# A change to a kernel

A Trainium2 kernel in raw Bass. Each change is traced through the code before it is run; then its result is given, and at the end why.

## The inputs

The reference program's inputs, by name, type and shape:

~~~text
L0_attn_x: float32 [1, 8192, 512]
L0_attn_Wq: float32 [512, 512]
L0_attn_Wk: float32 [512, 512]
L0_attn_Wv: float32 [512, 512]
L0_attn_Wf1: float32 [512, 32]
L0_attn_Wf2: float32 [32, 512]
L0_attn_Wg: float32 [512, 16]
L0_attn_Wo1: float32 [512, 32]
L0_attn_Wo2: float32 [32, 512]
L0_attn_ln_w: float32 [512]
L0_attn_Wout: float32 [512, 512]
L0_ffn_kernel: bfloat16 [512, 512]
L0_ffn_input_scale: float32 [1]
L0_ffn_kernel_scale: float32 [1]
L0_ffn_bias: bfloat16 [512]
~~~

## The kernel

This version passes the check below. Parts that the changes do not touch are left out, as marked.

~~~python
import concourse.bass as bass
from concourse import mybir
from contextlib import ExitStack
F32 = mybir.dt.float32
BF16 = mybir.dt.bfloat16
U32 = mybir.dt.uint32
ALU = mybir.AluOpType
ACT = mybir.ActivationFunctionType
P = 128
T = 8192
D = 512
KD = D // P
HD = 32
H = D // HD
NG = D // P
HG = H // NG
CH = 16
SUB = CH // 2
MI = 2 * CH
NCH = T // CH
BT = 512
QT = 2048
# ... lines 23 to 37 left out
LN_EPS = 1e-5
# ... lines 39 to 41 left out
class Count:
    def __init__(self, sem, per):
        self.sem, self.per = sem, per
    def at(self, n, c):
        return n * self.per + c
class Chain:
    def __init__(self, eng, sem, n, per):
        self.eng, self.sem, self.n, self.per, self.c = eng, sem, n, per, 0
    def tick(self, ins):
        self.c += 1
        ins.then_inc(self.sem, 1)
        return self.c
    def wait(self, c=None):
        self.eng.wait_ge(self.sem, self.n * self.per + (self.c if c is None else c) + 1)
    def link(self, ins):
        self.tick(ins)
        self.wait()
    def end(self):
        assert self.c == self.per, (self.c, self.per)
class Semaphores(list):
# ... lines 62 to 64 left out
    def prime(self, nc):
        with nc.Block() as block:
            @block.gpsimd
            def _(pool):
                for s in self:
                    pool.sem_inc(s, 1)
# ... lines 71 to 73 left out
def settle(eng, passed):
    eng.sem_inc(passed, 1)
def program(nc, x_d, Wq_d, Wk_d, Wv_d, Wf1_d, Wf2_d, Wg_d, Wo1_d, Wo2_d, lnw_d, Wout_d,
# ... lines 77 to 86 left out
    with ExitStack() as top:
# ... lines 88 to 93 left out
        for has_q, q0, q1 in ((False, 0, 2), (True, 2, NQ)):
            phase(project, consts, scratch, x_r, out_r, Wq_d, Wk_d, Wv_d, Wf1_d, Wf2_d, Wg_d,
                  kern_d, sin_d, sk_d, bias_d, has_q, q0, q1)
# ... lines 97 to 99 left out
def make_constants(nc, top):
    ident = top.enter_context(nc.sbuf_tensor("ident", [P, P], F32))
    ones_bd = top.enter_context(nc.sbuf_tensor("ones_bd", [P, HG, HD], F32))
    spread = top.enter_context(nc.sbuf_tensor("spread", [H, NG, HG, HD], F32))
    made = top.enter_context(nc.semaphore("consts_made"))
    with nc.Block() as block:
        @block.gpsimd
        def _(pool):
            pool.memset(ident[:], 0.0).then_inc(made, 1)
            pool.memset(ones_bd[:], 1.0).then_inc(made, 1)
            pool.memset(spread[:], 0.0).then_inc(made, 1)
# ... lines 111 to 115 left out
            pool.affine_select(out=spread[:], in_=spread[:], compare_op=ALU.not_equal, fill=-1.0,
# ... lines 117 to 122 left out
    return dict(ident=ident, ones_bd=ones_bd, spread=spread)
EXP_BITS = 0x7F800000
FP8_MIN = 2.0 ** -6
FP8_MAGIC = 1.5 * 2.0 ** 20
def project(nc, sems, ctx, consts, scratch, x_r, out_r, Wq_d, Wk_d, Wv_d, Wf1_d, Wf2_d, Wg_d,
            kern_d, sin_d, sk_d, bias_d, has_q, q0, q1):
    tag = "pq" if has_q else "p"
    def sb(name, shape, dt=F32):
        return ctx.enter_context(nc.sbuf_tensor(f"{tag}_{name}", shape, dt))
    def sem(name):
        return sems.new(nc, f"{tag}_{name}")
    NT = BT // P
    NB = QT // BT
    ident, ones_bd, spread = consts["ident"], consts["ones_bd"], consts["spread"]
    wk, wv = sb("wk", [P, KD, D]), sb("wv", [P, KD, D])
    wq = sb("wq", [P, KD, D]) if has_q else None
    wf1, wf2, wg = sb("wf1", [P, KD, HD]), sb("wf2", [HD, D]), sb("wg", [P, KD, H])
    kraw, kq = sb("kraw", [P, KD, D], BF16), sb("kq", [P, KD, D], BF16)
    bias = sb("bias", [P, D], BF16)
# ... lines 142 to 144 left out
    x = sb("x", [P, 2, NT, D])
    xn = sb("xn", [P, NT, D])
    xnT = sb("xnT", [P, 2, KD, BT])
    st, mv = sb("st", [P, NT, 6]), sb("mv", [P, NT, 2])
    ve, lnv, rs, nt = sb("ve", [P, NT]), sb("lnv", [P, NT]), sb("rs", [P, NT]), sb("nt", [P, NT])
    vq, cq = sb("vq", [P, KD, BT]), sb("cq", [P, KD, BT])
    xb, xq = sb("xb", [P, KD, BT], BF16), sb("xq", [P, KD, BT], BF16)
    f1 = sb("f1", [HD, BT])
    yg, bg, beta = sb("yg", [H, BT]), sb("bg", [H, BT]), sb("beta", [H, BT])
    kr, k2, kn, av = (sb(n, [P, NG, BT]) for n in ("kr", "k2", "kn", "av"))
    vt, z, lz = (sb(n, [P, NG, BT]) for n in ("vt", "z", "lz"))
    qt = sb("qt", [P, NG, BT]) if has_q else None
    kss = sb("kss", [P, NG, BT])
    yb = sb("yb", [P, NT, D], BF16)
    yo = sb("yo", [P, NT, D])
# ... lines 160 to 162 left out
    JA = 4 + 2 + 4 + 4 + (4 if has_q else 0) + 4
    JD = 12
    NLOAD = 11 if has_q else 10
    loaded = sem("weights_loaded")
    x_in = [sem(f"x_in{b}") for b in range(2)]
    setup = sem("setup")
    kern_ready = sem("kern_ready")
    act_psum = Count(sem("act_psum_full"), JA)
    act_free = Count(sem("act_psum_free"), JA)
    dve_psum = Count(sem("dve_psum_full"), JD)
    dve_free = Count(sem("dve_psum_free"), JD)
    var_ready = Count(sem("var_ready"), 1)
    rs_raw = Count(sem("rs_raw"), 1)
    xn_ready = Count(sem("xn_ready"), NT)
    xnT_ready = Count(sem("xnT_ready"), 1)
    v_scaled = Count(sem("v_scaled"), 1)
    cq_ready = Count(sem("magic_ready"), 1)
    xq_ready = Count(sem("xq_ready"), 1)
    k_sq = Count(sem("k_squared"), 1)
    kss_ready = Count(sem("k_sumsq_ready"), 1)
    rn_ready = Count(sem("k_rnorm_ready"), 1)
    kn_ready = Count(sem("kn_ready"), 1)
    z_ready = Count(sem("z_ready"), 1)
    lz_ready = Count(sem("log_z_ready"), 1)
    lf_ready = Count(sem("lf_ready"), 1)
    bln_ready = Count(sem("beta_log_ready"), 1)
    blm_ready = Count(sem("beta_arg_ready"), 1)
    beta_ready = Count(sem("beta_ready"), 1)
    a_ready = Count(sem("a_ready"), 1)
    silu_k = Count(sem("silu_k_ready"), 1)
    silu_v = Count(sem("silu_v_ready"), 1)
    silu_q = Count(sem("silu_q_ready"), 1)
    yb_ready = Count(sem("ffn_ready"), NT)
# ... lines 196 to 202 stand in the diff
    sems.prime(nc)
    with nc.Block() as block:
        def store_block(sp, i, s):
            n = i * NB + s
            it = (i + q0) * NG
            cols = slice(s * BT, (s + 1) * BT)
            sp.wait_ge(silu_v.sem, silu_v.at(n, 1) + 1)
            settle(sp, passed_sp)
            sp.dma_start(scratch["src"][bass.ds(it, NG), :, 2, cols].rearrange("g p t -> p g t"), vt[:]).then_inc(stored_v, 16)
            if has_q:
                sp.wait_ge(silu_q.sem, silu_q.at(n, 1) + 1)
                settle(sp, passed_sp)
                sp.dma_start(scratch["src"][bass.ds(it, NG), :, 4, cols].rearrange("g p t -> p g t"), qt[:]).then_inc(stored_q, 16)
            sp.wait_ge(lf_ready.sem, lf_ready.at(n, 1) + 1)
            settle(sp, passed_sp)
            sp.dma_start(scratch["src"][bass.ds(it, NG), :, 3, cols].rearrange("g p t -> p g t"), z[:]).then_inc(stored_lf, 16)
            sp.wait_ge(kn_ready.sem, kn_ready.at(n, 1) + 1)
            settle(sp, passed_sp)
            sp.dma_start(scratch["src"][bass.ds(it, NG), :, 0, cols].rearrange("g p t -> p g t"), kn[:]).then_inc(stored_k, 16)
            sp.wait_ge(a_ready.sem, a_ready.at(n, 1) + 1)
            settle(sp, passed_sp)
            sp.dma_start(scratch["src"][bass.ds(it, NG), :, 1, cols].rearrange("g p t -> p g t"), av[:]).then_inc(stored_a, 16)
            sp.wait_ge(yo_ready.sem, yo_ready.at(n, 2 * NT) + 1)
            settle(sp, passed_sp)
            row = (i * NB + (q0 * NB + s)) * BT
            sp.dma_start(out_r[bass.ds(row, BT), :].rearrange("(j p) d -> p j d", p=P), yo[:]).then_inc(stored_y, 16)
        @block.sync
        def _(sp):
            for dst, src in ((wk, Wk_d), (wv, Wv_d), (wf1, Wf1_d), (wg, Wg_d), (kraw, kern_d)) \
                    + (((wq, Wq_d),) if has_q else ()):
                sp.dma_start(dst[:], src.rearrange("(k p) n -> p k n", p=P)).then_inc(loaded, 16)
            sp.dma_start(wf2[:], Wf2_d).then_inc(loaded, 16)
            sp.dma_start(bias[:], bias_d.rearrange("(a n) -> a n", a=1).to_broadcast([P, D])).then_inc(loaded, 16)
# ... lines 236 to 238 left out
            with sp.Fori(0, turns) as i:
                for s in range(NB):
                    n = i * NB + s
                    sp.wait_ge(yo_ready.sem, n * NT + 1)
                    settle(sp, passed_sp)
                    row = (i * NB + (q0 * NB + s)) * BT
                    sp.dma_start(x[:, s % 2, :, :],
                                 x_r[bass.ds(row, BT), :].rearrange("(j p) d -> p j d", p=P)).then_inc(x_in[s % 2], 16)
                    if s > 0:
                        store_block(sp, i, s - 1)
                store_block(sp, i, NB - 1)
            for sm in (stored_y, stored_k, stored_a, stored_v, stored_lf) + ((stored_q,) if has_q else ()):
                sp.wait_ge(sm, 16 * turns * NB + 1)
        @block.gpsimd
        def _(pool):
            pool.sem_inc(yo_ready.sem, NT)
            with pool.Fori(0, turns) as i:
                for s in range(NB):
                    n = i * NB + s
                    b = s % 2
                    ch = Chain(pool, pool_self, n, 2 + NT)
                    pool.wait_ge(xnT_ready.sem, xnT_ready.at(n, 1) + 1)
                    if s == 0:
                        pool.wait_ge(kern_ready, 1 + 1)
                    pool.wait_ge(yb_ready.sem, n * NT + 1)
                    settle(pool, passed_pool)
                    ch.link(pool.tensor_copy(xb[:], xnT[:, b]))
                    settle(pool, passed_pool)
                    pool.tensor_scalar(vq[:], xb[:], rsc[:, 0:1], None, ALU.mult).then_inc(v_scaled.sem, 1)
                    pool.wait_ge(cq_ready.sem, cq_ready.at(n, 1) + 1)
                    ch.link(pool.tensor_tensor(vq[:], vq[:], cq[:], ALU.add))
                    pool.tensor_tensor(xq[:], vq[:], cq[:], ALU.subtract).then_inc(xq_ready.sem, 1)
                    pool.wait_ge(silu_k.sem, silu_k.at(n, 1) + 1)
                    pool.tensor_tensor(k2[:], kr[:], kr[:], ALU.mult).then_inc(k_sq.sem, 1)
                    pool.wait_ge(rn_ready.sem, rn_ready.at(n, 1) + 1)
                    pool.wait_ge(stored_k, n * 16 + 1)
                    pool.wait_ge(a_ready.sem, n + 1)
                    pool.tensor_tensor(kn[:], kr[:], kss[:], ALU.mult).then_inc(kn_ready.sem, 1)
                    pool.wait_ge(stored_y, n * 16 + 1)
                    for j in range(NT):
                        pool.wait_ge(yb_ready.sem, yb_ready.at(n, j + 1) + 1)
                        ch.link(pool.tensor_tensor(yb[:, j], yb[:, j], bias[:], ALU.add))
                        pool.tensor_tensor(yo[:, j], yb[:, j], x[:, b, j], ALU.add).then_inc(yo_ready.sem, 1)
                    ch.end()
        @block.scalar
# ... lines 284 to 304 stand in the diff
                    act.wait_ge(act_free.sem, act_free.at(n, job[0] + 3) + 1)
                    act.sem_inc(xnT_ready.sem, 1)
# ... lines 307 to 312 stand in the diff
                        take(kr[:, g, :], ACT.Silu)
                    act.wait_ge(act_free.sem, act_free.at(n, job[0] + 3) + 1)
                    act.sem_inc(silu_k.sem, 1)
                    act.wait_ge(stored_v, n * 16 + 1)
                    for g in range(NG):
                        take(vt[:, g, :], ACT.Silu)
                    act.wait_ge(act_free.sem, act_free.at(n, job[0] + 3) + 1)
                    act.sem_inc(silu_v.sem, 1)
                    if has_q:
                        act.wait_ge(stored_q, n * 16 + 1)
                        for g in range(NG):
# ... lines 324 to 339 stand in the diff
                    act.wait_ge(yo_ready.sem, n * NT + NT + 1)
                    for j in range(NT):
                        act.wait_ge(act_psum.sem, act_psum.at(n, job[0] + 1) + 1)
                        act.activation(yb[:, j, :], psA[(s * JA + job[0]) % 4][:], ACT.Identity, scale=osc[:])\
                           .then_inc(act_free.sem, 1)
                        job[0] += 1
                        act.wait_ge(act_free.sem, act_free.at(n, job[0] + 3) + 1)
                        act.sem_inc(yb_ready.sem, 1)
                    assert job[0] == JA
                    ch.end()
        @block.vector
        def _(dve):
            ns = [0]
            def slink(ins):
                ns[0] += 1
                ins.then_inc(kern_steps, 1)
                dve.wait_ge(kern_steps, ns[0] + 1)
            dve.sem_inc(dve_free.sem, 3)
            dve.wait_ge(loaded, NLOAD * 16 + 1)
            slink(dve.memset(nscale[:], NBIAS))
            slink(dve.reciprocal(rsc[:, 0:1], scal[:, 0:1]))
            slink(dve.reciprocal(rsc[:, 1:2], scal[:, 1:2]))
            slink(dve.tensor_tensor(osc[:], scal[:, 0:1], scal[:, 1:2], ALU.mult))
            dve.sem_inc(setup, 1)
            wtmp = vq[:]
            slink(dve.tensor_scalar(wtmp, kraw[:], rsc[:, 1:2], None, ALU.mult))
            slink(dve.tensor_scalar(cq[:].bitcast(U32), wtmp.bitcast(U32), EXP_BITS, None, ALU.bitwise_and))
            slink(dve.tensor_scalar(cq[:], cq[:], FP8_MIN, FP8_MAGIC, ALU.max, ALU.mult))
# ... lines 368 to 407 stand in the diff
                    dve.wait_ge(dve_free.sem, dve_free.at(n, 4 + 3) + 1)
                    dve.sem_inc(z_ready.sem, 1)
                    dve.wait_ge(bln_ready.sem, bln_ready.at(n, 1) + 1)
                    dve.scalar_tensor_tensor(out=yg[:], in0=yg[:], scalar=0.0, in1=bg[:], op0=ALU.min,
                                             op1=ALU.subtract).then_inc(blm_ready.sem, 1)
# ... lines 413 to 423 stand in the diff
                        dve.tensor_tensor(av[:, g, :], bank()[:], kn[:, g, :], ALU.mult).then_inc(dve_free.sem, 1)
                    dve.wait_ge(dve_free.sem, dve_free.at(n, 12 + 3) + 1)
                    dve.sem_inc(a_ready.sem, 1)
                    ch.end()
        @block.tensor
        def _(pe):
            pe.wait_ge(loaded, NLOAD * 16 + 1)
            pe.wait_ge(kern_ready, 1 + 1)
            with pe.Fori(0, turns) as i:
                for s in range(NB):
                    n = i * NB + s
                    b = s % 2
                    ja, jd = [0], [0]
                    def bank_a():
                        pe.wait_ge(act_free.sem, act_free.at(n, ja[0]) + 1)
                        ja[0] += 1
                        return psA[(s * JA + ja[0] - 1) % 4]
                    def bank_d():
                        pe.wait_ge(dve_free.sem, dve_free.at(n, jd[0]) + 1)
                        jd[0] += 1
                        return psD[(s * JD + jd[0] - 1) % 4]
                    pe.wait_ge(xn_ready.sem, xn_ready.at(n, NT) + 1)
                    for kd in range(KD):
                        ps = bank_a()
                        for j in range(NT):
                            last = nc.tensor.transpose(ps[:, j * P:(j + 1) * P], xn[:, j, kd * P:(kd + 1) * P], ident[:])
                        last.then_inc(act_psum.sem, 1)
                    pe.wait_ge(xnT_ready.sem, xnT_ready.at(n, 1) + 1)
                    def product(ps, w, rows):
                        for kd in range(KD):
                            last = nc.tensor.matmul(ps[0:rows, :], w(kd), xnT[:, b, kd, :],
                                                    start=(kd == 0), stop=(kd == KD - 1))
# ... lines 456 to 477 stand in the diff
                        ps = bank_a()
                        for kd in range(KD):
# ... lines 480 to 485 stand in the diff
def chunks(nc, sems, ctx, consts, scratch):
    def sb(name, shape, dt=F32):
        return ctx.enter_context(nc.sbuf_tensor(f"c_{name}", shape, dt))
    def sem(name):
        return sems.new(nc, f"c_{name}")
    ident = consts["ident"]
    RG = PU // RC
    NS = PT // SUB
    W = PU * MI
    NB = 3
    src = sb("src", [P, NB, NSRC, PT])
    keep = sb("keep", [P, NS, SUB])
    g8 = sb("g8", [P, PT])
    gm = sb("gm", [P, 2, PT, 2])
    dm, he = sb("dm", [P, 2, W]), sb("he", [P, 2, W])
    en, ff = sb("en", [P, PT, 2]), sb("ff", [P, PT, 2])
    LQ = MI + CH
    LQS = LQ + CH + SUB
    NMOV = 96
    lqx = sb("lqx", [P, 2, (PU + 1) * LQS])
    lqv = lqx[:].rearrange("p b (u x) -> p b u x", x=LQS)[:, :, 0:PU]
    lq, lq8 = lqv[:, :, :, 0:LQ], lqv[:, :, :, LQ:LQS]
    rr = sb("rr", [P, 2, MI, 2, PU])
    l0, re = sb("l0", [P, PU, MI]), sb("re", [P, PU, MI])
    vm = sb("vm", [P, PT, 2])
# ... lines 511 to 526 left out
    def ps(name, banks):
        return ctx.enter_context(nc.psum_tensor(f"c_{name}", [P, banks * 512], F32))
    psD, psC = ([ps(f"{m}{i}", n) for i in range(2)] for m, n in (("psD", 2), ("psC", 1)))
    psL = psC
    psW = ps("psW", 2)
# ... lines 532 to 540 left out
    x_in = [sem(f"pieces_in{b}") for b in range(NB)]
# ... lines 542 to 555 left out
    passed_sp, passed_dve = sem("passed_sp"), sem("passed_dve")
# ... lines 557 to 565 left out
    def run(eng, body):
        for a, b, has_q in turns(body):
            with eng.Fori(a, b) as i:
                body(i, has_q, True, True, True)
        body(ITEMS, True, False, True, True)
        body(ITEMS + 1, True, False, False, True)
    def loads(i, p):
        b = p % NB
        return i * len(range(b, NP, NB)) + p // NB + 1
    def freed(i, p):
        return i * NP + (p - NB + 1 if p >= NB else max(range(p, NP, NB)) - NP + 1)
    def solve_rounds(eng, ch, tmp, h0, h1, first, last):
        nh = h1 - h0
        tlh = tl[:].rearrange("p s h r -> p h s r")
        for r in range(first, last):
# ... lines 581 to 584 left out
            ch.link(eng.tensor_tensor(t, col, row, ALU.mult))
            acc = tlh[:, h0:h1, r + 1:MI, 0:r]
            ch.link(eng.tensor_tensor(acc, acc, t, ALU.add))
    with nc.Block() as block:
        @block.sync
        def _(sp):
            def load(i, p, has_q):
                sp.wait_ge(src_free, freed(i, p) + 2 + 1)
                settle(sp, passed_sp)
                ns = NSRC if has_q else NSRC - 1
                sp.dma_start(src[:, p % NB, 0:ns, :], scratch["src"][bass.ds(i, 1), :, 0:ns, p * PT:(p + 1) * PT]
                             .rearrange("a p m t -> p (a m) t")).then_inc(x_in[p % NB], 16)
            def bd_right(i, p):
                j = i * NP + p
                sp.wait_ge(rows_l, j + 1 + 1)
                settle(sp, passed_sp)
                sp.wait_ge(prods, j + 1 + 1)
                settle(sp, passed_sp)
# ... lines 603 to 605 left out
            def out_right(i, p, has_q):
                j = i * NP + p
                sp.wait_ge(tm_ready, j + 1 + 1)
                settle(sp, passed_sp)
                sp.dma_start(scratch["lv"][bass.ds(i, 1), :, p, :].rearrange("a p x -> p (a x)"),
                             lv[:, p % 2].rearrange("p u m d -> p (u m d)")).then_inc(store1[p % 2], 16)
                if has_q:
                    sp.wait_ge(aq_free, (i - NOQ) * NP + p + 2 + 1)
                    settle(sp, passed_sp)
                rw = RW if has_q else RQ0
                sp.dma_start(scratch["rec"][bass.ds(i, 1), :, p * RG:(p + 1) * RG, 0:rw].rearrange("a p u c -> p (a u) c"),
                             rec[:, p % 2, :, 0:rw]).then_inc(store1[p % 2], 16)
            def bd_left(c, p):
                j = c * NP + p
                sp.wait_ge(uw, 2 * j + 1)
                settle(sp, passed_sp)
# ... lines 622 to 626 left out
            def out_left(c, p):
                sp.wait_ge(wt_ready, c * NP + p + 1 + 1)
                settle(sp, passed_sp)
                sp.dma_start(scratch["uw"][bass.ds(c, 1), :, p * RG:(p + 1) * RG, :].rearrange("a p u c -> p (a u) c"),
                             uwsb[:, p % 2]).then_inc(store2[p % 2], 16)
            def body(i, has_q, make, solve, out):
                if make:
                    load(i, 0, has_q)
                    load(i, 1, has_q)
                if out:
                    sp.wait_ge(tt_ready, i - 2 + 1 + 1)
                    settle(sp, passed_sp)
                    for b in range(2):
                        sp.wait_ge(store1[b], (i - 2 + 1) * (NP // 2 * 32) + 1)
                        settle(sp, passed_sp)
                    bd_left(i - 2, 0)
                for p in range(NP):
                    if make:
                        if p + 2 < NP:
                            load(i, p + 2, has_q)
                        bd_right(i, p)
                        if p:
                            out_right(i, p - 1, has_q)
# ... lines 650 to 654 left out
                if make:
                    out_right(i, NP - 1, has_q)
# ... lines 657 to 664 left out
        def _(pool):
            n = [0]
            def link(ins):
                n[0] += 1
                ins.then_inc(pool_setup, 1)
                pool.wait_ge(pool_setup, n[0] + 1)
# ... lines 671 to 687 left out
            pool.sem_inc(setup, 1)
            def body(i, has_q, make, solve, out):
                if solve:
                    ch = Chain(pool, pool_solve, i - 1, SOLVE_STEPS)
                    pool.wait_ge(mats, i - 1 + 2)
                    solve_rounds(pool, ch, tmpg, HD_DVE, HG, 1, MI - 1)
                    pool.sem_inc(solved, 1)
                    ch.end()
            run(pool, body)
        @block.scalar
        def _(act):
            def body(i, has_q, make, solve, out):
# ... lines 700 to 713 left out
                for p in range(NP):
                    if make:
# ... lines 716 to 719 left out
                        act.activation(en[:].rearrange("p t m -> p (t m)"), dm[:, b], ACT.Exp, scale=-1.0)
                        act.activation(dm[:, b], dm[:, b], ACT.Exp)
                        act.activation(ff[:], gm[:, b], ACT.Exp)
                        act.activation(he[:, b], he[:, b], ACT.Exp).then_inc(exps, 1)
                        act.activation(vm[:, :, 1], src[:, p % NB, 2, :], ACT.Copy).then_inc(vm_ready, 1)
# ... lines 725 to 730 left out
                if solve:
# ... lines 732 to 737 left out
                    act.sem_inc(tt_ready, 1)
                if make:
# ... lines 740 to 747 left out
                    act.sem_inc(mats, 1)
# ... lines 749 to 751 left out
        def _(dve):
            dve.wait_ge(setup, 1 + 1)
            for s, credit in ((src_free, 2), (exps, 1), (prods, 2), (prods_free, 1), (lanes_free, 1), (aq_free, 1), (uw, 2), (uw_free, 1)):
                dve.sem_inc(s, credit)
            dve.sem_inc(setup, 1)
            def front(i, p):
                j = i * NP + p
                b = p % 2
                ch = Chain(dve, front_steps, j, 5)
                gmv = gm[:, b].rearrange("p (n s) m -> p n s m", s=SUB)
                g8v = g8[:].rearrange("p (n s) -> p n s", s=SUB)
                dve.wait_ge(x_in[p % NB], loads(i, p) * 16 + 1)
                ch.link(dve.tensor_tensor_scan(out=g8[:], data0=keep[:].rearrange("p n s -> p (n s)"),
                                               data1=src[:, p % NB, 3, :], initial=0.0, op0=ALU.mult, op1=ALU.add))
                dve.wait_ge(exps, j + 1)
                ch.tick(dve.tensor_copy(gm[:, b, :, 1], g8[:]))
# ... lines 768 to 770 left out
                end = g8v[:, :, SUB - 1:SUB].to_broadcast([P, NS, 2 * SUB])
                ch.tick(dve.tensor_tensor(dm[:, b].rearrange("p (n s) -> p n s", n=NS), gmn, mid, ALU.subtract))
                ch.link(dve.tensor_tensor(he[:, b].rearrange("p (n s) -> p n s", n=NS), end, gmn, ALU.subtract))
                dve.sem_inc(gm_ready, 1)
                ch.end()
            def grouped(t):
                return t.rearrange("p (a r) t -> p a r t", r=RC)
            def back(i, p, has_q):
                j = i * NP + p
                b = p % 2
                ch = Chain(dve, back_steps, j, 3)
# ... lines 782 to 784 left out
                kk = src[:, p % NB, 0, :].unsqueeze(2).to_broadcast([P, PT, 2])
                aa = src[:, p % NB, 1, :].unsqueeze(2).to_broadcast([P, PT, 2])
# ... lines 787 to 795 left out
                dve.tensor_tensor(v3t(rd), full(kk), full(en[:]), ALU.mult)
                dve.tensor_tensor(v3t(r8), half(kk, 0), half(hh, 0), ALU.mult)
                dve.tensor_tensor(v3(lq[:, b, :, 0:MI]), full(aa), full(ep), ALU.mult)
                gf = ff[:].rearrange("p (u t) m -> p u (t m)", u=PU)
                gfirst, gsec = gf[:, :, CH - 1:CH], gf[:, :, MI - 1:MI]
                if has_q:
                    qv = src[:, p % NB, 4, :].rearrange("p (u t) -> p u t", u=PU)
                    dve.tensor_tensor(lq[:, b, :, MI:MI + CH], qv, ep[:, :, 1].rearrange("p (u t) -> p u t", u=PU), ALU.mult)
                    ffq = ff[:, :, 1].rearrange("p (u t) -> p u t", u=PU)
                    dve.tensor_tensor(lq8[:, b, :, CH:CH + SUB], qv[:, :, SUB:CH], ffq[:, :, SUB:CH], ALU.mult)
                ch.link(dve.tensor_tensor(v3(lq8[:, b, :, 0:CH]), half(aa, 1), half(ff[:], 1), ALU.mult))
                dve.sem_inc(rows_l, 1)
                dve.tensor_tensor(v3(l0[:, :, 0:CH]), half(aa, 0), half(ff[:], 0), ALU.mult)
                dve.tensor_tensor(l0[:, :, CH:MI], lq8[:, b, :, 0:CH], gfirst.to_broadcast([P, PU, CH]), ALU.mult)
                dve.tensor_tensor(v3(re[:, :, CH:MI]), half(kk, 1), half(hh, 1), ALU.mult)
                ch.link(dve.tensor_tensor(re[:, :, 0:CH], r8.rearrange("p m u -> p u m"), gsec.to_broadcast([P, PU, CH]), ALU.mult))
                dve.wait_ge(store1[b], pair(i, p) * 32 + 1)
                if has_q:
                    q0v = rec[:, b, :, RQ0:RAQ].rearrange("p a (t r) -> p a r t", r=RC)
                    dve.tensor_tensor(q0v[:, :, :, 0:SUB], grouped(qv[:, :, 0:SUB]), grouped(ffq[:, :, 0:SUB]), ALU.mult)
                    dve.tensor_tensor(q0v[:, :, :, SUB:CH], grouped(lq8[:, b, :, CH:CH + SUB]),
                                      grouped(gfirst.to_broadcast([P, PU, SUB])), ALU.mult)
                dve.tensor_tensor(rec[:, b, :, RGAM:RQ0].unsqueeze(3), grouped(gfirst), grouped(gsec), ALU.mult)
# ... lines 819 to 824 left out
                for s in (tm_ready, rows_ready, src_free):
                    dve.sem_inc(s, 1)
                ch.end()
# ... lines 828 to 834 left out
            def read_q(i, p):
                jq = (i - NOQ) * NP + p
                b = p % 2
                ch = Chain(dve, q_steps, jq, 1)
# ... lines 839 to 841 left out
                settle(dve, passed_dve)
                ch.link(dve.copy_predicated(out=aqv, data=pq, mask=grouped(
                    qmask[:].bitcast(U32).unsqueeze(1).to_broadcast([P, PU, CH]))))
                settle(dve, passed_dve)
                dve.copy_predicated(out=aqv[:, :, :, SUB:CH], data=grouped(pc), mask=grouped(
                    cmask[:].bitcast(U32).unsqueeze(1).to_broadcast([P, PU, SUB]))).then_inc(aq_free, 1)
                ch.end()
            def body(i, has_q, make, solve, out):
                if make:
                    front(i, 0)
                ch = Chain(dve, dve_solve, i - 1, SOLVE_STEPS) if solve else None
                for p in range(NP):
                    if make:
                        if p + 1 < NP:
                            front(i, p + 1)
                        back(i, p, has_q)
# ... lines 858 to 861 left out
                    if p and make and has_q:
# ... lines 863 to 865 left out
                if solve:
                    dve.sem_inc(solved, 1)
                    ch.end()
                if make and has_q:
# ... lines 870 to 875 left out
                for k in range(NB_IN):
# ... lines 877 to 880 left out
                    settle(dve, passed_dve)
                    for h in range(HG):
                        last = dve.copy_predicated(out=tl[:, s0:s0 + 4, h, r0:r0 + CH], data=bank[:, :, h, r0:r0 + CH],
                                                   mask=lmask[:, s0 - r0:s0 - r0 + 4, :].bitcast(U32))
# ... lines 885 to 887 left out
        def _(pe):
            def left(t):
                return t.rearrange("p h m -> p (h m)")
            def body(i, has_q, make, solve, out):
# ... lines 892 to 903 left out
                def products(p):
# ... lines 905 to 909 left out
                    if has_q:
                        pe.wait_ge(aq_free, (i - NOQ) * NP + p + 1)
                    for u in range(PU):
                        for ps, o, k, x in ((psD[b], u // RC * 512 + u % RC * LQ, 0, 0), (psC[b], u * (CH + SUB), 1, LQ)):
                            o2 = u * LQS + x
                            last = nc.tensor.matmul(ps[:, o:o + NMOV], left(bda[:, b, :, :, k, u]), lqx[:, b, o2:o2 + NMOV],
# ... lines 916 to 932 left out
                if make:
                    pe.wait_ge(prods_free, (i + 1) * NP + 1 + 1)
                    if has_q:
# ... lines 936 to 944 left out
def chain_states(nc, sems, ctx, scratch):
    def sb(name, shape, dt=F32):
        return ctx.enter_context(nc.sbuf_tensor(f"s_{name}", shape, dt))
    def sem(name):
        return sems.new(nc, f"s_{name}")
# ... lines 950 to 957 left out
    NOUTC = HG * CH
    S = sb("S", [P, 2, 2, NF + SPARE, HD])
# ... lines 960 to 963 left out
    psO = [ctx.enter_context(nc.psum_tensor(f"s_psO{i}", [P, 512], F32)) for i in range(2)]
# ... lines 965 to 1001 left out
    passed_sp, passed_dve, passed_pool = (sem(f"passed_{e}") for e in ("sp", "dve", "pool"))
    sems.prime(nc)
    with nc.Block() as block:
        @block.gpsimd
        def _(pool):
# ... lines 1007 to 1009 left out
            def body(q, g0, n2, no2, par, out):
                n = n2 * 2 + par
                pool.wait_ge(in_m[par], n2 * LM + LM + 1)
                for c in range(RC):
                    m = n * RC + c
                    for f, gs in enumerate(halves):
                        pool.wait_ge(s_done[f], m + 1 + 1)
                        pool.tensor_tensor(GS[:, gs], S[:, c % 2, f, 0:NF], gam[:, par, gs, c:c + 1].to_broadcast([P, NG // 2, HD]),
                                           ALU.mult).then_inc(g_done[f], 1)
            groups(pool, body)
        @block.sync
        def _(sp):
            sp.wait_ge(zeroed, 6 + 1)
            def body(q, g0, n2, no2, par, out):
# ... lines 1024 to 1026 left out
                settle(sp, passed_sp)
# ... lines 1028 to 1042 left out
        def _(act):
            act.sem_inc(o_read, 1)
# ... lines 1045 to 1063 left out
        def _(dve):
            dve.wait_ge(zeroed, 6 + 1)
            dve.sem_inc(used, 1)
            for f in range(2):
                dve.sem_inc(s_done[f], 1)
            def body(q, g0, n2, no2, par, out):
                n, no = n2 * 2 + par, no2 * 2 + par
                dve.wait_ge(in_m[par], n2 * LM + LM + 1)
                for c in range(RC):
# ... lines 1073 to 1076 left out
                    for f, gs in enumerate(halves):
                        dve.wait_ge(x_full[f], m + 1 + 1)
                        dve.tensor_tensor(X[:, a, f, 0:NF], u[:, par, gs, c, :],
                                          psX[f][:, 0:P // 2].rearrange("p (g v) -> p g v", v=HD), ALU.add).then_inc(x_done[f], 1)
                    for f, gs in enumerate(halves):
                        dve.wait_ge(g_done[f], m + 1 + 1)
                        dve.wait_ge(s_full[f], m + 1 + 1)
                        dve.tensor_tensor(S[:, b, f, 0:NF], GS[:, gs],
                                          psS[f][:, 0:P // 2].rearrange("p (g v) -> p g v", v=HD), ALU.add).then_inc(s_done[f], 1)
# ... lines 1086 to 1089 left out
                dve.sem_inc(used, 1)
            groups(dve, body)
        @block.tensor
        def _(pe):
            pe.wait_ge(zeroed, 6 + 1)
            def body(q, g0, n2, no2, par, out):
# ... lines 1096 to 1099 left out
                for c in range(RC):
                    m = n * RC + c
                    a = c % 2
                    for ps, w, rhs, ready, done in ((psX, bdw, S, s_done, x_full), (psS, bdr, X, x_done, s_full)):
                        for f in range(2):
                            pe.wait_ge(ready[f], m + 1 + 1)
                            for k in range(NG // 2):
                                g = f * NG // 2 + k
                                last = nc.tensor.matmul(ps[f][:, k * HD:k * HD + NMOV], chunk(w[:, par, g], c), streamed(rhs, a, g),
                                                        start=True, stop=True)
                            last.then_inc(done[f], 1)
                    if out:
                        pe.wait_ge(o_read, no * RC + c + 1)
                        for g in range(NG):
                            ps = psO[c % 2][0:HG * CH, g * HD:g * HD + NOUTC]
                            nc.tensor.matmul(ps, chunk(bdq[:, par, g], c), streamed(S, a, g, NOUTC), start=True, stop=False)
                            last = nc.tensor.matmul(ps, chunk(bda[:, par, g], c), streamed(X, a, g, NOUTC), start=False, stop=True)
                        last.then_inc(o_full, 1)
            groups(pe, body)
def finish(nc, sems, ctx, consts, scratch, x_r, out_r, Wo1_d, Wo2_d, lnw_d, Wout_d):
    def sb(name, shape, dt=F32):
        return ctx.enter_context(nc.sbuf_tensor(f"f_{name}", shape, dt))
    def sem(name):
        return sems.new(nc, f"f_{name}")
    ident = consts["ident"]
    wout, wo1, wo2 = sb("wout", [P, KD, D]), sb("wo1", [P, KD, HD]), sb("wo2", [HD, D])
    lnw = sb("lnw", [P, D])
    o, x, r, res = (sb(m, [P, 2, 2, D]) for m in ("o", "x", "r", "res"))
    xn, yn, gate = (sb(m, [P, 2, D]) for m in ("xn", "yn", "gate"))
    xnT, ynT = sb("xnT", [P, KD, 2, P]), sb("ynT", [P, KD, 2, P])
    g1 = sb("g1", [HD, 2, P])
    def norm_tiles(tag):
        return [sb(f"{m}{tag}", [P, 2, c]) for m, c in (("st", 6), ("mv", 2), ("ve", 1), ("lnv", 1), ("rs", 1), ("nt", 1))]
    stats_x, stats_y = norm_tiles("x"), norm_tiles("y")
    psX, psG, psY, psO = (ctx.enter_context(nc.psum_tensor(f"f_ps{m}", [P, 2 * 512], F32)) for m in "XGYO")
# ... lines 1135 to 1138 left out
    xn_r, xT_f, xT_r, g1_f, g1_r, g_f, g_r = (sem(m) for m in ("xn", "xT_full", "xT", "g1_full", "g1", "gate_full", "gate"))
    yn_r, yT_f, yT_r, o_f, res_r = (sem(m) for m in ("yn", "yT_full", "yT", "o_full", "res"))
    dve_gate, dve_out = sem("dve_gate_steps"), sem("dve_out_steps")
    passed_sp, passed_dve = sem("passed_sp"), sem("passed_dve")
# ... lines 1143 to 1157 left out
    def kept(t, i, par, k, rows):
        first = (i * 4 + 2 * par + k) * (3 * P) + 1
        return t[bass.ds(first, 3 * rows - 2), :][0:3 * rows - 2:3, :]
    with nc.Block() as block:
        @block.sync
        def _(sp):
# ... lines 1164 to 1171 left out
            def body(i, par, rows):
                sp.wait_ge(res_r, i * 2 + par + 1)
                settle(sp, passed_sp)
                for k, n in enumerate(rows):
                    sp.dma_start(x[0:n, par, k], kept(x_r, i, par, k, n)).then_inc(rows_in[par], 16)
                for k, n in enumerate(rows):
# ... lines 1178 to 1183 left out
        def _(act):
            def rsqrt(j, stats, var, ln, rs_ready):
                _, _, ve, lnv, rs, _ = stats
                act.wait_ge(var, j + 1 + 1)
                act.activation(lnv[:], ve[:], ACT.Ln).then_inc(ln, 1)
                act.wait_ge(ln, j + 1 + 1)
                act.activation(rs[:], lnv[:], ACT.Exp, scale=-0.5).then_inc(rs_ready, 1)
            def by_tile(ps):
                return ps[:].rearrange("p (a k t) -> p k a t", a=2, k=KD)
# ... lines 1193 to 1202 left out
            def store(j, i, par, rows):
                act.wait_ge(res_r, j + 2 + 1)
                for k, n in enumerate(rows):
                    act.dma_start(kept(out_r, i, par, k, n), res[0:n, par, k]).then_inc(stored[par], 16)
            def make_gate(j, par):
                rsqrt(j, stats_x, var_x, ln_x, rs_x)
                gate_tail(j)
            def output(j, i, par):
                rsqrt(j, stats_y, var_y, ln_y, rs_y)
                out_copy(j)
                store(j, i, par, (P, tail))
            def both(j, i, par, j1, i1, par1):
                rsqrt(j, stats_y, var_y, ln_y, rs_y)
                rsqrt(j1, stats_x, var_x, ln_x, rs_x)
# ... lines 1217 to 1223 left out
        def _(dve):
            dve.wait_ge(loaded, (1 + NG + 2 * HG) * 16 + 1)
            dve.sem_inc(res_r, 1)
            def variance(ch, stats, src, var):
                st, mv, ve = stats[:3]
                for k in range(2):
                    ch.link(dve.bn_stats(st[:, k], src[:, k]))
                    settle(dve, passed_dve)
                    ch.link(dve.bn_aggr(mv[:, k], st[:, k]))
                ch.link(dve.tensor_scalar(ve[:], mv[:, :, 1:2], LN_EPS, None, ALU.add))
                dve.sem_inc(var, 1)
            def normalised(ch, j, stats, src, dst, rs_ready):
                _, mv, ve, _, rs, nt = stats
                dve.wait_ge(rs_ready, j + 1 + 1)
                ch.link(dve.tensor_tensor(nt[:], rs[:], rs[:], ALU.mult))
                ch.link(dve.tensor_tensor(nt[:], nt[:], ve[:], ALU.mult))
# ... lines 1240 to 1252 left out
            def x_rows(ch, j, par):
                normalised(ch, j, stats_x, x[:, par], xn, rs_x).then_inc(xn_r, 1)
# ... lines 1255 to 1259 left out
            def y_rows(ch, j, par):
                ch.link(normalised(ch, j, stats_y, o[:, par], yn, rs_y))
                dve.tensor_tensor(yn[:], yn[:], lnw[:].unsqueeze(1).to_broadcast([P, 2, D]), ALU.mult).then_inc(yn_r, 1)
                ch.end()
            def add(j, i, par):
                dve.wait_ge(o_f, j + 1 + 1)
                dve.wait_ge(stored[par], i * 32 + 1)
                dve.tensor_tensor(res[:, par], psO[:].rearrange("p (a d) -> p a d", a=2), r[:, par], ALU.add).then_inc(res_r, 1)
# ... lines 1268 to 1285 left out
        def _(pe):
            pe.wait_ge(loaded, (1 + NG + 2 * HG) * 16 + 1)
            def transposes(ps, rows, full_sem):
# ... lines 1289 to 1346 left out
~~~

## The check

Each version is built for the chip and then run in the instruction-level simulator with its race detector on. The run must end, and the outputs must be finite and agree with the reference within bounds. A version can fail by a data race, a semaphore race, a deadlock, NaN or inf, wrong values, a read of memory that it has not written, or a refusal by the build. The simulator fills memory that was never written with NaN and refuses most reads of bytes that still belong to an earlier tile.

## Change 1, to the kernel above

~~~diff
--- before.py
+++ after.py
@@ -196,7 +196,9 @@
     yo_ready = Count(sem("rows_ready"), NT)
     stored_y = sem("stored_rows")
     stored_k, stored_a, stored_v, stored_lf, stored_q = (sem(f"stored_{n}") for n in ("k", "a", "v", "lf", "q"))
-    act_self, dve_self, pool_self = sem("act_steps"), sem("dve_steps"), sem("pool_steps")
+    act_self, pool_self = sem("act_steps"), sem("pool_steps")
+    dve_steps = sem("dve_steps")
+    act_norm, dve_norm = sem("act_norm_steps"), sem("dve_norm_steps")
     kern_steps = sem("kernel_steps")
     turns = q1 - q0
     passed_sp, passed_dve, passed_pool = (sem(f"passed_{e}") for e in ("sp", "dve", "pool"))
@@ -284,21 +286,26 @@
         def _(act):
             act.sem_inc(act_free.sem, 3)
             act.wait_ge(setup, 1 + 1)
+            def rsqrt(n):
+                ch = Chain(act, act_norm, n, 1)
+                act.wait_ge(var_ready.sem, var_ready.at(n, 1) + 1)
+                act.wait_ge(xn_ready.sem, n * NT + 1)
+                ch.link(act.activation(lnv[:], ve[:], ACT.Ln))
+                act.activation(rs[:], lnv[:], ACT.Exp, scale=-0.5).then_inc(rs_raw.sem, 1)
+                ch.end()
             with act.Fori(0, turns) as i:
                 for s in range(NB):
                     n = i * NB + s
                     b = s % 2
                     job = [0]
-                    ch = Chain(act, act_self, n, 1 + 2 + 2 + 1)
+                    ch = Chain(act, act_self, n, 2 + 2 + 1)
                     def take(out, func, done=None, scale=1.0, rows=P):
                         act.wait_ge(act_psum.sem, act_psum.at(n, job[0] + 1) + 1)
                         act.activation(out, psA[(s * JA + job[0]) % 4][0:rows, :], func, scale=scale)\
                            .then_inc(act_free.sem, 1)
                         job[0] += 1
-                    act.wait_ge(var_ready.sem, var_ready.at(n, 1) + 1)
-                    act.wait_ge(xn_ready.sem, n * NT + 1)
-                    ch.link(act.activation(lnv[:], ve[:], ACT.Ln))
-                    act.activation(rs[:], lnv[:], ACT.Exp, scale=-0.5).then_inc(rs_raw.sem, 1)
+                    if s == 0:
+                        rsqrt(n)
                     act.wait_ge(xq_ready.sem, n + 1)
                     for kd in range(KD):
                         take(xnT[:, b, kd, :], ACT.Copy)
@@ -307,6 +314,16 @@
                     act.wait_ge(dve_psum.sem, dve_psum.at(n, 0) + 1)
                     take(f1[:], ACT.Copy, rows=HD)
                     take(yg[:], ACT.Copy, rows=H)
+                    ch.link(act.activation(bg[:], yg[:], ACT.Abs))
+                    ch.link(act.activation(bg[:], bg[:], ACT.Exp, scale=-1.0))
+                    act.activation(bg[:], bg[:], ACT.Ln, bias=1.0).then_inc(bln_ready.sem, 1)
+                    act.wait_ge(z_ready.sem, z_ready.at(n, 1) + 1)
+                    act.wait_ge(lf_ready.sem, n + 1)
+                    ch.link(act.activation(lz[:], z[:], ACT.Abs))
+                    ch.link(act.activation(lz[:], lz[:], ACT.Exp, scale=-1.0))
+                    act.activation(lz[:], lz[:], ACT.Ln, bias=1.0).then_inc(lz_ready.sem, 1)
+                    act.wait_ge(blm_ready.sem, blm_ready.at(n, 1) + 1)
+                    act.activation(beta[:], yg[:], ACT.Exp).then_inc(beta_ready.sem, 1)
                     act.wait_ge(a_ready.sem, n + 1)
                     act.wait_ge(kn_ready.sem, n + 1)
                     for g in range(NG):
@@ -324,16 +341,8 @@
                             take(qt[:, g, :], ACT.Silu)
                         act.wait_ge(act_free.sem, act_free.at(n, job[0] + 3) + 1)
                         act.sem_inc(silu_q.sem, 1)
-                    ch.link(act.activation(bg[:], yg[:], ACT.Abs))
-                    ch.link(act.activation(bg[:], bg[:], ACT.Exp, scale=-1.0))
-                    act.activation(bg[:], bg[:], ACT.Ln, bias=1.0).then_inc(bln_ready.sem, 1)
-                    act.wait_ge(z_ready.sem, z_ready.at(n, 1) + 1)
-                    act.wait_ge(lf_ready.sem, n + 1)
-                    ch.link(act.activation(lz[:], z[:], ACT.Abs))
-                    ch.link(act.activation(lz[:], lz[:], ACT.Exp, scale=-1.0))
-                    act.activation(lz[:], lz[:], ACT.Ln, bias=1.0).then_inc(lz_ready.sem, 1)
-                    act.wait_ge(blm_ready.sem, blm_ready.at(n, 1) + 1)
-                    act.activation(beta[:], yg[:], ACT.Exp).then_inc(beta_ready.sem, 1)
+                    if s + 1 < NB:
+                        rsqrt(n + 1)
                     act.wait_ge(kss_ready.sem, kss_ready.at(n, 1) + 1)
                     ch.link(act.activation(kss[:], kss[:], ACT.Ln, scale=NSC))
                     act.activation(kss[:], kss[:], ACT.Exp, scale=-0.5, bias=nscale[:]).then_inc(rn_ready.sem, 1)
@@ -368,40 +377,43 @@
             slink(dve.tensor_tensor(wtmp, wtmp, cq[:], ALU.add))
             slink(dve.tensor_tensor(kq[:], wtmp, cq[:], ALU.subtract))
             dve.sem_inc(kern_ready, 1)
+            def statistics(n, i, s):
+                ch = Chain(dve, dve_norm, n, NT + NT + 1 + 4)
+                b = s % 2
+                dve.wait_ge(x_in[b], (i * (NB // 2) + s // 2) * 16 + 16 + 1)
+                for j in range(NT):
+                    ch.tick(dve.bn_stats(st[:, j, :], x[:, b, j, :]))
+                ch.wait()
+                settle(dve, passed_dve)
+                for j in range(NT):
+                    ch.tick(dve.bn_aggr(mv[:, j, :], st[:, j, :]))
+                ch.wait()
+                ch.link(dve.tensor_scalar(ve[:], mv[:, :, 1], LN_EPS, None, ALU.add))
+                dve.sem_inc(var_ready.sem, 1)
+                return ch
+            def rows(n, b, ch):
+                dve.wait_ge(rs_raw.sem, rs_raw.at(n, 1) + 1)
+                ch.link(dve.tensor_tensor(nt[:], rs[:], rs[:], ALU.mult))
+                ch.link(dve.tensor_tensor(nt[:], nt[:], ve[:], ALU.mult))
+                ch.link(dve.tensor_scalar(nt[:], nt[:], -0.5, 1.5, ALU.mult, ALU.add))
+                ch.link(dve.tensor_tensor(rs[:], nt[:], rs[:], ALU.mult))
+                ch.end()
+                dve.wait_ge(xnT_ready.sem, n + 1)
+                for j in range(NT):
+                    dve.tensor_scalar(xn[:, j, :], x[:, b, j, :], mv[:, j, 0:1], rs[:, j:j + 1],
+                                      ALU.subtract, ALU.mult).then_inc(xn_ready.sem, 1)
             with dve.Fori(0, turns) as i:
                 for s in range(NB):
                     n = i * NB + s
                     b = s % 2
-                    ch = Chain(dve, dve_self, n, NT + NT + 1 + 4 + 1)
+                    ch = Chain(dve, dve_steps, n, 1)
                     job = [0]
                     def bank():
                         dve.wait_ge(dve_psum.sem, dve_psum.at(n, job[0] + 1) + 1)
                         job[0] += 1
                         return psD[(s * JD + job[0] - 1) % 4]
-                    dve.wait_ge(x_in[b], (i * (NB // 2) + s // 2) * 16 + 16 + 1)
-                    for j in range(NT):
-                        ch.tick(dve.bn_stats(st[:, j, :], x[:, b, j, :]))
-                    ch.wait()
-                    settle(dve, passed_dve)
-                    for j in range(NT):
-                        ch.tick(dve.bn_aggr(mv[:, j, :], st[:, j, :]))
-                    ch.wait()
-                    ch.tick(dve.tensor_scalar(ve[:], mv[:, :, 1], LN_EPS, None, ALU.add))
-                    ch.wait()
-                    dve.sem_inc(var_ready.sem, 1)
-                    dve.wait_ge(rs_raw.sem, rs_raw.at(n, 1) + 1)
-                    ch.link(dve.tensor_tensor(nt[:], rs[:], rs[:], ALU.mult))
-                    ch.link(dve.tensor_tensor(nt[:], nt[:], ve[:], ALU.mult))
-                    ch.link(dve.tensor_scalar(nt[:], nt[:], -0.5, 1.5, ALU.mult, ALU.add))
-                    ch.link(dve.tensor_tensor(rs[:], nt[:], rs[:], ALU.mult))
-                    dve.wait_ge(xnT_ready.sem, n + 1)
-                    for j in range(NT):
-                        dve.tensor_scalar(xn[:, j, :], x[:, b, j, :], mv[:, j, 0:1], rs[:, j:j + 1],
-                                          ALU.subtract, ALU.mult).then_inc(xn_ready.sem, 1)
-                    dve.wait_ge(v_scaled.sem, v_scaled.at(n, 1) + 1)
-                    dve.wait_ge(xq_ready.sem, n + 1)
-                    ch.link(dve.tensor_scalar(cq[:].bitcast(U32), vq[:].bitcast(U32), EXP_BITS, None, ALU.bitwise_and))
-                    dve.tensor_scalar(cq[:], cq[:], FP8_MIN, FP8_MAGIC, ALU.max, ALU.mult).then_inc(cq_ready.sem, 1)
+                    if s == 0:
+                        rows(n, b, statistics(n, i, s))
                     dve.wait_ge(stored_lf, n * 16 + 1)
                     for g in range(NG):
                         dve.tensor_scalar(z[:, g, :], bank()[:], ZMIN, None, ALU.max).then_inc(dve_free.sem, 1)
@@ -413,11 +425,19 @@
                     dve.wait_ge(lz_ready.sem, lz_ready.at(n, 1) + 1)
                     dve.scalar_tensor_tensor(out=z[:], in0=z[:], scalar=0.0, in1=lz[:], op0=ALU.min,
                                              op1=ALU.subtract).then_inc(lf_ready.sem, 1)
+                    dve.wait_ge(v_scaled.sem, v_scaled.at(n, 1) + 1)
+                    dve.wait_ge(xq_ready.sem, n + 1)
+                    ch.link(dve.tensor_scalar(cq[:].bitcast(U32), vq[:].bitcast(U32), EXP_BITS, None, ALU.bitwise_and))
+                    dve.tensor_scalar(cq[:], cq[:], FP8_MIN, FP8_MAGIC, ALU.max, ALU.mult).then_inc(cq_ready.sem, 1)
+                    if s + 1 < NB:
+                        norm = statistics(n + 1, i, s + 1)
                     dve.wait_ge(kn_ready.sem, n + 1)
                     for g in range(NG):
                         dve.tensor_scalar(kss[:, g, :], bank()[:], NORM_EPS ** 2, None, ALU.max).then_inc(dve_free.sem, 1)
                     dve.wait_ge(dve_free.sem, dve_free.at(n, 8 + 3) + 1)
                     dve.sem_inc(kss_ready.sem, 1)
+                    if s + 1 < NB:
+                        rows(n + 1, 1 - b, norm)
                     dve.wait_ge(kn_ready.sem, kn_ready.at(n, 1) + 1)
                     dve.wait_ge(stored_a, n * 16 + 1)
                     for g in range(NG):
@@ -456,22 +476,18 @@
                         return last
                     product(bank_a(), lambda kd: wf1[:, kd, :], HD).then_inc(act_psum.sem, 1)
                     product(bank_a(), lambda kd: wg[:, kd, :], H).then_inc(act_psum.sem, 1)
-                    for w in (wk, wv) + ((wq,) if has_q else ()):
-                        for g in range(NG):
-                            product(bank_a(), lambda kd: w[:, kd, g * P:(g + 1) * P], P).then_inc(act_psum.sem, 1)
+                    pe.wait_ge(act_free.sem, act_free.at(n, KD + 1 + 3) + 1)
                     for g in range(NG):
                         ps = bank_d()
                         nc.tensor.matmul(ps[:], wf2[:, g * P:(g + 1) * P], f1[:], start=True, stop=True)\
                           .then_inc(dve_psum.sem, 1)
+                    for w in (wk, wv) + ((wq,) if has_q else ()):
+                        for g in range(NG):
+                            product(bank_a(), lambda kd: w[:, kd, g * P:(g + 1) * P], P).then_inc(act_psum.sem, 1)
                     pe.wait_ge(k_sq.sem, k_sq.at(n, 1) + 1)
                     for g in range(NG):
                         ps = bank_d()
                         nc.tensor.matmul(ps[:], ones_bd[:].rearrange("p h c -> p (h c)"), k2[:, g, :],
-                                         start=True, stop=True).then_inc(dve_psum.sem, 1)
-                    pe.wait_ge(beta_ready.sem, beta_ready.at(n, 1) + 1)
-                    for g in range(NG):
-                        ps = bank_d()
-                        nc.tensor.matmul(ps[:], spread[:, g].rearrange("p h c -> p (h c)"), beta[:],
                                          start=True, stop=True).then_inc(dve_psum.sem, 1)
                     pe.wait_ge(xq_ready.sem, xq_ready.at(n, 1) + 1)
                     for j in range(NT):
@@ -480,6 +496,11 @@
                             last = nc.tensor.matmul(ps[:], xq[:, kd, j * P:(j + 1) * P], kq[:, kd, :],
                                                     start=(kd == 0), stop=(kd == KD - 1))
                         last.then_inc(act_psum.sem, 1)
+                    pe.wait_ge(beta_ready.sem, beta_ready.at(n, 1) + 1)
+                    for g in range(NG):
+                        ps = bank_d()
+                        nc.tensor.matmul(ps[:], spread[:, g].rearrange("p h c -> p (h c)"), beta[:],
+                                         start=True, stop=True).then_inc(dve_psum.sem, 1)
                     assert ja[0] == JA and jd[0] == JD
 NSC = 2.0 ** 20
 NBIAS = 10.0 * 0.6931471805599453
~~~

### Trace

1. The diff in order.
- Hunk 1: `dve_self` goes; `dve_steps`, `act_norm`, `dve_norm` appear.
- Hunk 2 (scalar): `rsqrt(n)` becomes a helper on `act_norm`, called at `s == 0`; the main chain's length falls from 6 to 5.
- Hunk 3: the `bg`, `lz` and `beta` activations move to just after `take(yg[:], ...)`.
- Hunk 4: they leave their old place after the Silu groups; `rsqrt(n + 1)` goes there when `s + 1 < NB`.
- Hunk 5 (vector): `statistics` and `rows` become helpers on `dve_norm`; the block's chain has 1 step.
- Hunk 6: the `cq` pair moves after `lf_ready`; `statistics(n + 1)` goes before the `kss` copies and `rows(n + 1)` after them.
- Hunk 7 (tensor): a wait on `act_free` for `f1`; the `wf2` products go before the k/v/q products.
- Hunk 8: the `spread` products go after the `kq` products.

2. Chain counts. Scalar `ch`: two links for `bg`, two for `lz`, one for `kss`, which is 5 = `2 + 2 + 1`. `act_norm`: one per block. `dve_norm`: NT + NT + 1 in `statistics`, then 4 in `rows` before `ch.end()`, matching `NT + NT + 1 + 4`. `dve_steps`: the single `cq` link. Every `end()` assertion holds. Each block n from 0 to the last gets exactly one normalisation: s = 0 does its own, and s = 0, 1, 2 do the next (NB = 2048/512 = 4).

3. Can the first block reach the moved activations? For n = 0 vector waits `x_in[0]` at 17, computes `ve`, and raises `var_ready` to 2. Scalar waits for 0+1+1 = 2 and `xn_ready` at 1 (primed), then raises `rs_raw` to 2. `rows` waits for 2, then `xnT_ready` at 1, also primed. Four `xn_ready` increments give 5, which tensor awaits. Four banks of transposes follow, scalar drains them, and `xnT_ready` reaches 2. Tensor then does the `wf1` and `wg` products as jobs 4 and 5. Nothing stops the flow here.

4. Scalar after that, as the new text reads: `take(f1[:], ACT.Copy, rows=HD)`, `take(yg[:], ACT.Copy, rows=H)`, `ch.link(act.activation(bg[:], yg[:], ACT.Abs))`. What orders the Abs after the write of `yg`? `take` waits on `act_psum` before its activation and attaches `.then_inc(act_free.sem, 1)` afterwards. It never waits on that increment. The Abs has no wait in front of it at all; `ch.link` waits only after the Abs.

5. Numbers for n = 0. `act_free` starts at 1 + 3 = 4. The `yg` copy is job 5, so its completion takes the value to 10. Seeing it would need a wait of `act_free.at(0, 6 + 3) + 1` = 10 on the scalar engine. The last such wait before the Abs is `act_free.at(n, job[0] + 3) + 1` after the four xnT takes: 4 + 3 + 1 = 8, covering jobs 0 to 3 only. The `act_psum` wait inside the `yg` take concerns the product arriving, and `dve_psum.at(n, 0)` concerns the previous block. The diff context shows these lines adjacent, so no omitted line sits between them.

6. What did the removed placement rely on? There the Abs followed the waits before `silu_k`, `silu_v` and perhaps `silu_q`, each on a later `act_free` count that includes job 5. Those waits did not come along.

7. Could the scalar queue's order be enough? The Trainium skill's PSUM page calls the ScalarE queue strict FIFO, which is issue order; its VectorE page warns that the DRAIN after every DVE op does not make a same-engine read-after-write safe, and reports a ScalarE accumulator output used as the next op's `scale` read stale without a semaphore. The kernel itself links dependent pairs: `lnv` to `rs`, `bg` to `bg`, `lz` to `lz`, `kss` to `kss`. The read of `yg[0:16, 0:512]` is therefore unordered with its write, on every block and every schedule.

8. The tensor wait for `f1`: `act_free.at(n, KD + 1 + 3) + 1` is 9 for n = 0, meaning 5 frees, so job 4 (`f1`) has been written. That input is closed. `f1` is overwritten in block n + 1 only after `dve_psum.at(n, 0)`, by which all 12 earlier vector-bank products are done; this includes `spread`, so `beta` is free too.

9. Is there a cycle in the new order? Vector in block n copies `z`, which needs `wf2`, which needs `f1`. Scalar waits `z_ready`, vector waits `bln_ready`, which scalar raised beforehand. Vector then waits `lz_ready` and scalar `blm_ready`; vector raises `blm_ready` before it waits for `lz_ready`. `cq` needs `v_scaled`, from gpsimd after `xnT_ready`. `statistics(n + 1)` needs the next load, which sync issues after `store_block` for n - 1, with no need of block n's end. Scalar's `rsqrt(n + 1)` needs `var_ready`, raised before the `kss` copies; vector's `rows(n + 1)` needs `rs_raw`, raised by scalar before it waits for `kss_ready`. No cycle.

10. Shared small buffers. `ve` is rewritten by `statistics(n + 1)` after block n's `rs_raw`, so the Ln has read it. `rs` is rewritten after `wait_ge(xn_ready.sem, n * NT + 1)` taken with n + 1, so block n's four `xn` rows have read it. `xn` is rewritten in `rows(n + 1)` after `xnT_ready` of block n, when its transposes have been consumed. The other slot of `x` was read by gpsimd in block n - 1; its load waits on `yo_ready`, value `(n + 1) * NT + 1` with an initial credit of NT, so those reads are over.

11. `bg` and `lz` reuse: the previous block's vector reads ended at `blm_ready` (awaited before `beta`) and at `lf_ready` (awaited by `act.wait_ge(lf_ready.sem, n + 1)`). Bank order stays z, kss, av on both sides of `psD`, and xnT, f1, yg, k, v, q, ffn on `psA`. New operands are the old ones, moved.

12. Weighing: the one fault is the scalar read of `yg` with no wait for its own copy's completion. It occurs in the first block, before any output is stored, and holds on all schedules. Stale or unwritten bytes could follow from it, but the unordered pair itself is met first. The forecast is that the race detector reports the write of `yg` by `take` against the Abs read.

Verdict before the run: it fails with a data race (chance of passing: 6 in 100).

### Result

The version failed with a data race.

~~~text
RaceCondition: Single-core race (core 0)
READ(p_yg) without proper synchronization with prior op WRITE(p_yg) which is Activation instruction #8, but this READ is only synchronized with Activation instructions through #6.
Prior Instruction I-699 : ACT Activation wait:S[p_act_psum_full]>=R[Activation_tmp_696] out=[dt.float32@p_yg_set:[[512, 16], [1, 512]]] in=[dt.float32@p_psA1_set:[[512, 16], [1, 512]], 0, 1, 0] func=ActivationFunctionType.Copy  update:S[p_act_psum_free]++1
Current Instruction I-700 : ACT Activation out=[dt.float32@p_bg_set:[[512, 16], [1, 512]]] in=[dt.float32@p_yg_set:[[512, 16], [1, 512]], 0, 1, 0] func=ActivationFunctionType.Abs  update:S[p_act_steps]++1
~~~

## Trying a fix

Steps 4 and 5 found this fault: I-699 is the `p_yg` copy, Activation #8, and I-700 the Abs, synchronized through #6, the last `xnT` take. A repair can make scalar wait until `act_free` counts job 5, after that take and before the Abs.

~~~diff
--- before.py
+++ after.py
@@ -315,4 +315,5 @@
                     take(f1[:], ACT.Copy, rows=HD)
                     take(yg[:], ACT.Copy, rows=H)
+                    act.wait_ge(act_free.sem, act_free.at(n, job[0] + 3) + 1)
                     ch.link(act.activation(bg[:], yg[:], ACT.Abs))
                     ch.link(act.activation(bg[:], bg[:], ACT.Exp, scale=-1.0))
~~~

After the take `job[0]` is 6, so block 0 waits for 10, exactly the prime, the credit of 3 and six completions, all raised by scalar itself; no new cycle can form. Later Abs steps are already linked or wait for vector. The remaining risk is a second fault among the moved normalisation, `cq` and `spread` steps that the early stop hid; their reuse waits trace clean, so a pass is likely. Chance of passing: 88 in 100.

The patched version passed the check.

The pass confirms that the one wait closes the race and that no second fault shows in the simulator; the patched version was not run on a chip. It cures the fault and adds only the needed order, giving up just the overlap of the Abs with the copy. "all raised by scalar itself" is false of the prime: `pool.sem_inc(s, 1)` raises it. By the printed code, moving the `bg`, `lz` and `beta` activations together below the `silu_k` wait would also order the pair, but it takes back part of the move and was not run. Moving the three `bg` activations alone would deadlock: scalar would wait for `blm_ready` before it raises `bln_ready`, for which vector waits first.

## Why change 1 failed

The deciding rule comes from the message: an activation's read must be synchronised with an earlier activation's write of the same bytes, though both run on ScalarE. Before the change the first wait after the key takes, before `silu_k`, asked in block 0 for 10 + 3 + 1 = 14, ten takes, job 5 among them. On a chip harm is possible but was not run: the Trainium skill's VectorE page measured stale same-engine reads, on ScalarE for an accumulator used as `scale`, not for a plain tile.

The trace in hindsight. The forecast was right. Step 5 decided it by counting which takes the last wait covers, and step 6 correctly found that the waits guarding the Abs stayed with the Silu groups. Step 8 gives the wrong index for the reuse of `f1`: in block n + 1 the wait asks for `dve_psum.at(n + 1, 0) + 1`, which counts block n's twelve products, while `at(n, 0)` would not; its conclusion stands. Step 9's finding of no cycle is consistent with the patched version's pass, which has the same order plus one wait; that pass also shows that the moves in steps 8, 10 and 11 bring no further failure in the simulator. The stale or unwritten bytes mentioned in step 12 remain not run.

To carry over. When a dependent instruction is moved up next to its producer on the same engine, list the waits it used to follow and compute whether any wait left in front of it counts the producer's completion, directly or through a signal that another engine raises after waiting for it; an increment attached to the producer orders nothing until something waits for it.
